# A change to a kernel

A Trainium2 kernel in raw Bass for eight cores. Each change is traced through the code before it is run; then its result is given, and at the end why.

## The inputs

From the reference program:

~~~python
kernel_name = 'mk_sandwich_d1_jaxref_2048_b9e46c'
def setup_inputs(seed: int = 0):
    np.random.seed(seed)
    _w = jnp.asarray
    def _L0_attn_setup():
        import jax, jax.numpy as jnp
        import numpy as np
        B, N, E, H = (1, 4096, 2048, 16)
        D = E // H
        DEGREE = 4
        LN_EPS = 1e-05
        ROPE_BASE = 10000.0
        def rope_cos_sin(n, d):
            inv_freq = 1.0 / ROPE_BASE ** (jnp.arange(0, d, 2, dtype=jnp.float32) / d)
            t = jnp.arange(n, dtype=jnp.float32)[:, None] * inv_freq[None, :]
            return (jnp.cos(t), jnp.sin(t))
        def apply_rope(x, cos, sin):
            x1, x2 = jnp.split(x, 2, axis=-1)
            c = cos[None, :, None, :]
            s = sin[None, :, None, :]
            return jnp.concatenate([x1 * c - x2 * s, x1 * s + x2 * c], axis=-1)
        def layernorm(x, scale, bias, eps=LN_EPS):
            m = jnp.mean(x, axis=-1, keepdims=True)
            v = jnp.var(x, axis=-1, keepdims=True)
            return (x - m) * jax.lax.rsqrt(v + eps) * scale + bias
        def polynomial_attention(q, k, v, degree, is_causal):
            a = jnp.einsum('bhnd,bhmd->bhnm', q, k) ** degree
            if is_causal:
                a = jnp.tril(a)
            denom = jnp.sum(a, axis=-1, keepdims=True)
            return jnp.einsum('bhnm,bhmd->bhnd', a / denom, v)
        key = jax.random.key(seed)
        k0, k1, k2 = jax.random.split(key, 3)
        x = jax.random.normal(k0, (B, N, E), dtype=jnp.float32)
        w_qkv = jax.random.normal(k1, (E, 3 * E), dtype=jnp.float32) * (1.0 / np.sqrt(E))
        w_out = jax.random.normal(k2, (E, E), dtype=jnp.float32) * (1.0 / np.sqrt(E))
        ln_scale = jnp.ones((D,), dtype=jnp.float32)
        ln_bias = jnp.zeros((D,), dtype=jnp.float32)
        return {'x': x, 'w_qkv': w_qkv, 'w_out': w_out, 'ln_scale': ln_scale, 'ln_bias': ln_bias}
    _L0_attn_in = _L0_attn_setup()
    def _L0_ffn_setup():
        import jax, jax.numpy as jnp
        import numpy as np
        def binarize_weight(w):
            alpha = jnp.mean(jnp.abs(w), axis=tuple(range(1, w.ndim)), keepdims=True)
            bw = jnp.where(w >= 0, 1.0, -1.0) * alpha
            return jax.lax.stop_gradient(bw - w) + w
        key = jax.random.key(seed)
        k1, k2, k3 = jax.random.split(key, 3)
        in_features, out_features = (2048, 2048)
        x = jax.random.normal(k1, (8, 2048, in_features), dtype=jnp.float32)
        std = np.sqrt(2.0 / out_features).astype(np.float32)
        weight = jax.random.normal(k2, (out_features, in_features), dtype=jnp.float32) * std
        bias = jax.random.normal(k3, (out_features,), dtype=jnp.float32) * 0.01
        return {'x': x, 'weight': weight, 'bias': bias}
    _L0_ffn_in = _L0_ffn_setup()
    _d = {
        "L0_attn_x": _L0_attn_in["x"],
        "L0_attn_w_qkv": _L0_attn_in["w_qkv"],
        "L0_attn_w_out": _L0_attn_in["w_out"],
        "L0_attn_ln_scale": _L0_attn_in["ln_scale"],
        "L0_attn_ln_bias": _L0_attn_in["ln_bias"],
        "L0_ffn_weight": _L0_ffn_in["weight"],
        "L0_ffn_bias": _L0_ffn_in["bias"],
    }
    _x0 = _d["L0_attn_x"]
    _d["L0_attn_x"] = jax.random.normal(jax.random.fold_in(jax.random.key(seed), 1), (8, 2048, 2048), dtype=_x0.dtype)
    del _x0
    return _d
~~~

## The kernel

This version passes the check below. Parts that the changes do not touch are left out, as marked.

~~~python
import contextlib
import numpy as np
import ml_dtypes
import concourse.bass as bass
import concourse.mybir as mybir
from concourse.ap import AP
# ... lines 7 to 12 stand in the diff
N = 2048
E = 2048
H = 16
D = 128
MC = 16
KC = 16
# ... lines 19 to 24 stand in the diff
    t = np.arange(N, dtype=np.float32)[:, None] * inv[None, :]
    cos = np.cos(t).astype(np.float32)
    sin = np.sin(t).astype(np.float32)
# ... lines 28 to 38 left out
    def wait_ge(self, sem, value):
        if value > self.top.get(sem.name, 0):
            self.eng.wait_ge(sem, value)
            self.top[sem.name] = value
# ... lines 43 to 85 left out
def build_nc():
    nc = bass.Bass("TRN2", target_bir_lowering=False)
    xh = nc.dram_tensor("xb", [N, E], F32, kind="ExternalInput")
    wqkv = nc.dram_tensor("wqkv", [E, 3 * E], F32, kind="ExternalInput")
# ... lines 90 to 105 stand in the diff
            return TE(nc.semaphore(name))
# ... lines 107 to 116 stand in the diff
        with contextlib.ExitStack() as sA:
            TA = sA.enter_context
            CT = TA(nc.sbuf_tensor("CT", [128, MC * 128], BF16))
# ... lines 120 to 123 left out
            OUTH = [TA(nc.sbuf_tensor(f"OUTH{i}", [128, N], BF16)) for i in range(2)]
            AFM = [TA(nc.sbuf_tensor(f"AFM{i}", [128, N], BF16)) for i in range(2)]
# ... lines 126 to 132 stand in the diff
            T2 = [TA(nc.sbuf_tensor(f"T2{i}", [128, 256], F32)) for i in range(2)]
            SUMS = TA(nc.sbuf_tensor("SUMS", [128, 32], F32))
            SS = TA(nc.sbuf_tensor("SS", [128, 32], F32))
# ... lines 136 to 139 left out
            QN = TA(nc.sbuf_tensor("QN", [128, MC * 256], BF16))
            P4S = [TA(nc.sbuf_tensor(f"P4S{i}", [128, 128], F32)) for i in range(4)]
            QFM = [TA(nc.sbuf_tensor(f"QFM{i}", [128, N], BF16)) for i in range(2)]
# ... lines 143 to 186 stand in the diff
        d_w = [[sem(f"d_w{i}_{k}") for k in range(3)] for i in range(2)]
        d_qk = [sem(f"d_qk{k}") for k in range(2)]
# ... lines 189 to 241 stand in the diff
            v.tensor_scalar(S[:, b0 + 2:b0 + 3], S[:, b0:b0 + 1], cp(C_I2048), None,
                            AOT.mult, AOT.bypass).then_inc(stp, 1)
            v.tensor_scalar(S[:, b0 + 3:b0 + 4], S[:, b0 + 1:b0 + 2], cp(C_I2048), None,
                            AOT.mult, AOT.bypass).then_inc(stp, 1)
            w.wait_ge(stp, base + 1)
            v.tensor_tensor(S[:, b0 + 4:b0 + 5], S[:, b0 + 2:b0 + 3],
                            S[:, b0 + 2:b0 + 3], AOT.mult).then_inc(stp, 1)
            w.wait_ge(stp, base + 3)
            v.tensor_tensor(S[:, b0 + 4:b0 + 5], S[:, b0 + 3:b0 + 4],
                            S[:, b0 + 4:b0 + 5], AOT.subtract).then_inc(stp, 1)
            w.wait_ge(dev, nth + 1)
            v.reciprocal(S[:, b0 + 6:b0 + 7], S[:, b0 + 5:b0 + 6]).then_inc(stp, 1)
            w.wait_ge(stp, base + 5)
        def ln_root_s(w, s, S, b0, stp, base, dev):
            w.wait_ge(stp, base + 4)
            s.activation(S[:, b0 + 5:b0 + 6], S[:, b0 + 4:b0 + 5], ACTF.Sqrt,
                         bias=cp(C_EPS)).then_inc(dev, 1)
        def pv_unit_t(w, t, h, i, j):
            u = unit(h, i, j)
            par = h % 2
# ... lines 262 to 279 left out
        def tensor_program(t):
            w = Seen(t)
            for kind, h, a, b in steps():
                if kind == "qkv":
# ... lines 284 to 288 left out
                    for kc in range(KC):
                        mm = t.matmul(
# ... lines 291 to 295 left out
                elif kind == "s":
                    i, j = a, b
                    par, u = h % 2, unit(h, i, j)
# ... lines 299 to 306 left out
                        pv_unit_t(w, t, h, i, j - LAG)
                elif kind == "end":
# ... lines 309 to 343 stand in the diff
                             (C_I2048, 1.0 / 2048.0), (C_EPS, EPS),
                             (C_TWO, 2.0), (C_ONE, 1.0)]:
                v.memset(CP[:, col:col + 1], val).then_inc(consts, 1)
# ... lines 347 to 359 stand in the diff
                v.tensor_scalar(LNC[b][:], XB[b][:], XS[:, 2:3], XS[:, 6:7],
                                AOT.subtract, AOT.mult).then_inc(lnc, 1)
# ... lines 362 to 368 stand in the diff
                    m, n = a, h * 16 + a
                    b = m % 2
                    w.wait_ge(pq, n + 1)
                    v.tensor_tensor(T1[b][:], PQ[b][:, 0:256],
                                    AP(CT, m * 128, [[MC * 128, 128], [0, 2], [1, 128]]),
                                    AOT.mult).then_inc(t1s, 1)
# ... lines 375 to 419 left out
                elif kind == "end":
# ... lines 421 to 427 left out
                    w.wait_ge(d_at[par], 16 * (h // 2))
                    for sub in range(4):
                        blk = i * 4 + sub
                        bank, off = sub // 2, 256 * (sub % 2)
                        v.tensor_scalar(OUTH[par][:, blk * 128:(blk + 1) * 128],
                                        PV[bank][:, off:off + 128],
                                        RINV[par][:, blk:blk + 1], None,
                                        AOT.mult, AOT.bypass).then_inc(oh, 1)
                elif kind == "fwsign":
# ... lines 437 to 496 stand in the diff
            for c in range(MC):
                ln_root_s(w, s, XS, 0, xst, 7 * c + 2, xsd)
            w.wait_ge(d_gam, 16)
            w.wait_ge(d_bet, 16)
            for kind, h, a, bb in steps():
                par = h % 2
                if kind == "qkv":
                    m, n = a, h * 16 + a
                    w.wait_ge(hst, 5 * h)
                    for k in range(2):
# ... lines 507 to 510 left out
                        s.activation(P4S[col % 4][:], QR[:, o:o + 128], ACTF.Square,
                                     accum_out=SS[:, col:col + 1]).then_inc(sq, 1)
# ... lines 513 to 515 left out
                elif kind == "final":
                    for k, fm in ((0, QFM), (1, KFM)):
                        w.wait_ge(d_qk[k], 16 * (h + 1))
                        s.activation(fm[par][:], fm[par][:], ACTF.Identity, bias=BET[:],
                                     scale=GAM[:]).then_inc(qf, 1)
                elif kind == "s":
# ... lines 522 to 529 left out
                    s.activation(S4B[u % 6][:, 0:nj], S2B[u % 4][:, 0:nj],
                                 ACTF.Square).then_inc(s4, 1)
                elif kind == "end":
# ... lines 533 to 535 left out
                    s.activation(RINV[par][:, i * 4:i * 4 + 4], DEN[par][:, i * 4:i * 4 + 4],
                                 ACTF.Ln).then_inc(lnd, 1)
                    w.wait_ge(lnd, 4 * h + i + 1)
# ... lines 539 to 600 stand in the diff
                        ).then_inc(d_st, 16)
            g.dma_start(out=TRI[:], in_=trih.ap()).then_inc(d_tri, 16)
# ... lines 603 to 606 left out
            for kind, h, a, b in steps():
                par = h % 2
                if kind == "wload":
                    w.wait_ge(pq, 16 * (h - 1))
                    for k, off in enumerate((h * 128, E + h * 128, 2 * E + h * 128)):
                        g.dma_start(out=AP(WH[par], k * 128,
                                           [[KC * 384, 128], [384, 16], [1, 128]]),
                                    in_=AP(wqkv, off, [[3 * E, 128], [3 * E * 128, 16],
# ... lines 615 to 698 stand in the diff
                b = c % 2
                w.wait_ge(lnc, c + 1)
                y.dma_start_transpose(
                    AP(LNXT, c * 128, [[KC * N, 128], [N, 16], [1, 128]]),
                    AP(LNC[b], 0, [[E, 128], [128, 16], [1, 128]])).then_inc(d_xt[b], 16)
            for kind, h, a, b in steps():
                par = h % 2
                if kind == "final":
                    w.wait_ge(qn, 32 * (h + 1))
                    w.wait_ge(ps, 40 * (h - 1))
                    for k, fm in ((0, QFM), (1, KFM)):
                        y.dma_start_transpose(
                            AP(fm[par], 0, [[N, 128], [128, 16], [1, 128]]),
                            QN[:, k * N:(k + 1) * N]).then_inc(d_qk[k], 16)
                elif kind == "spill":
                    w.wait_ge(oh, 16 * (h + 1))
                    w.wait_ge(d_as[par], 16 * (h // 2))
                    y.dma_start_transpose(
# ... lines 717 to 759 stand in the diff
            tensor_program(t)
        @block.vector
# ... lines 762 to 774 left out
def kernel(L0_attn_x, L0_attn_w_qkv, L0_attn_w_out, L0_attn_ln_scale,
# ... lines 776 to 781 left out
    base = {
        "wqkv": np.ascontiguousarray(np.asarray(L0_attn_w_qkv, np.float32)),
# ... lines 784 to 790 stand in the diff
    in_maps = [dict(base, xb=np.ascontiguousarray(x[b])) for b in range(8)]
    res = run_bass_kernel_spmd(nc, in_maps, core_ids=list(range(8)))
    return np.stack([np.asarray(res.results[b]["out"], np.float32)
                     for b in range(8)], axis=0)
~~~

## The check

Each version is built for the chip and then run in the instruction-level simulator with its race detector on. The run must end, and the outputs must be finite and agree with the reference within bounds. A version can fail by a data race, a semaphore race, a deadlock, NaN or inf, wrong values, a read of memory that it has not written, or a refusal by the build. The simulator fills memory that was never written with NaN and refuses most reads of bytes that still belong to an earlier tile.

## Change 1, to the kernel above

~~~diff
--- before.py
+++ after.py
@@ -7,6 +7,7 @@
 from concourse.bass_utils import run_bass_kernel_spmd
 F32 = mybir.dt.float32
 BF16 = mybir.dt.bfloat16
+FP8 = mybir.dt.float8e4
 AOT = mybir.AluOpType
 ACTF = mybir.ActivationFunctionType
 AX = mybir.AxisListType
@@ -19,6 +20,7 @@
 NB = 4
 EPS = 1e-5
 LAG = 4
+BLAG = 2
 SHIFT = 3
 def host_consts():
     inv = 1.0 / (10000.0 ** (np.arange(0, D, 2, dtype=np.float32) / D))
@@ -90,16 +92,14 @@
     wout = nc.dram_tensor("wout", [E, E], F32, kind="ExternalInput")
     gam = nc.dram_tensor("gam", [D], F32, kind="ExternalInput")
     bet = nc.dram_tensor("bet", [D], F32, kind="ExternalInput")
-    fw = nc.dram_tensor("fw", [E, E], F32, kind="ExternalInput")
+    fwt = nc.dram_tensor("fwt", [E, E], F32, kind="ExternalInput")
     fb = nc.dram_tensor("fb", [E], F32, kind="ExternalInput")
     ctabh = nc.dram_tensor("ctab", [N, D], BF16, kind="ExternalInput")
     stabh = nc.dram_tensor("stab", [N, D], BF16, kind="ExternalInput")
     trih = nc.dram_tensor("tri", [128, 128], BF16, kind="ExternalInput")
     out_h = nc.dram_tensor("out", [N, E], F32, kind="ExternalOutput")
-    attnt_h = nc.dram_tensor("attnt_sc", [E, N], BF16, kind="Internal")
-    out1_h = nc.dram_tensor("out1_sc", [N, E], F32, kind="Internal")
-    lnx2t_h = nc.dram_tensor("lnx2t_sc", [E, N], BF16, kind="Internal")
-    swt_h = nc.dram_tensor("swt_sc", [E, N], BF16, kind="Internal")
+    attn_h = nc.dram_tensor("attn_sc", [MC, 128, H, 128], BF16, kind="Internal")
+    sgn_h = nc.dram_tensor("sgn_sc", [E, E], FP8, kind="Internal")
     with contextlib.ExitStack() as top:
         TE = top.enter_context
         def sem(name):
@@ -107,10 +107,9 @@
         LNXT = TE(nc.sbuf_tensor("LNXT", [128, KC * N], BF16))
         GAM = TE(nc.sbuf_tensor("GAM", [128, 1], F32))
         BET = TE(nc.sbuf_tensor("BET", [128, 1], F32))
-        BIASF = TE(nc.sbuf_tensor("BIASF", [128, 16], F32))
         CP = TE(nc.sbuf_tensor("CP", [128, 8], F32))
-        ALPHA = TE(nc.sbuf_tensor("ALPHA", [128, 16], F32))
-        ALPHACC = TE(nc.sbuf_tensor("ALPHACC", [128, 16], F32))
+        ACC = TE(nc.sbuf_tensor("ACC", [128, E], F32))
+        ONE = TE(nc.sbuf_tensor("ONE", [128, 128], F32))
         C_ZERO, C_I128, C_I2048, C_EPS, C_TWO, C_ONE = 0, 1, 2, 3, 4, 5
         def cp(col):
             return CP[:, col:col + 1]
@@ -126,7 +125,6 @@
             XB = [TA(nc.sbuf_tensor(f"XB{i}", [128, E], F32)) for i in range(2)]
             LNC = [TA(nc.sbuf_tensor(f"LNC{i}", [128, E], BF16)) for i in range(2)]
             XS = TA(nc.sbuf_tensor("XS", [128, 8], F32))
-            SCR = TA(nc.sbuf_tensor("SCR", [128, E], BF16))
             WH = [TA(nc.sbuf_tensor(f"WH{i}", [128, KC * 384], BF16)) for i in range(2)]
             QR = TA(nc.sbuf_tensor("QR", [128, MC * 256], F32))
             T1 = [TA(nc.sbuf_tensor(f"T1{i}", [128, 256], F32)) for i in range(2)]
@@ -143,44 +141,40 @@
             KFM = [TA(nc.sbuf_tensor(f"KFM{i}", [128, N], BF16)) for i in range(2)]
             VPAD = [TA(nc.sbuf_tensor(f"VPAD{i}", [128, MC * 129], BF16))
                     for i in range(2)]
-            S2B = [TA(nc.sbuf_tensor(f"S2B{i}", [128, 512], BF16)) for i in range(4)]
             S4B = [TA(nc.sbuf_tensor(f"S4B{i}", [128, 512], BF16)) for i in range(6)]
             PQ = [TA(nc.psum_tensor(f"PQ{i}", [128, 512], F32)) for i in range(2)]
             PS = [TA(nc.psum_tensor(f"PS{i}", [128, 512], F32)) for i in range(4)]
             PV = [TA(nc.psum_tensor(f"PV{i}", [128, 512], F32)) for i in range(2)]
             XB0B = XB[0].bitcast(BF16)
             XB1B = XB[1].bitcast(BF16)
+            S2B = [XB1B[:, i * 512:(i + 1) * 512] for i in range(4)]
+            XB0E = XB[0].bitcast(FP8)
+            XB0U = XB[0].bitcast(mybir.dt.uint16)
+            XB1U = XB[1].bitcast(mybir.dt.uint16)
         with contextlib.ExitStack() as sB:
             TB = sB.enter_context
-            ATK = [TB(nc.sbuf_tensor(f"ATK{i}", [128, KC * 512], BF16))
-                   for i in range(2)]
-            XB2 = [TB(nc.sbuf_tensor(f"XB2{i}", [128, E], F32)) for i in range(4)]
-            APJT = [TB(nc.sbuf_tensor(f"APJT{i}", [128, 512], BF16))
-                    for i in range(4)]
-            APJ = [TB(nc.sbuf_tensor(f"APJ{i}", [128, 4 * E], BF16))
-                   for i in range(2)]
-            SCB = TB(nc.sbuf_tensor("SCB", [128, E], BF16))
-            O1 = [TB(nc.sbuf_tensor(f"O1{i}", [128, E], F32)) for i in range(2)]
-            LN2C = [TB(nc.sbuf_tensor(f"LN2C{i}", [128, E], BF16))
-                    for i in range(2)]
-            L2F = [TB(nc.sbuf_tensor(f"L2F{i}", [128, KC * 128], BF16))
-                   for i in range(2)]
-            BS = TB(nc.sbuf_tensor("BS", [128, 32], F32))
-            PB = [TB(nc.psum_tensor(f"PB{i}", [128, 512], F32)) for i in range(4)]
-        with contextlib.ExitStack() as sC:
-            TC = sC.enter_context
-            LX = [TC(nc.sbuf_tensor(f"LX{i}", [128, KC * 512], BF16))
-                  for i in range(2)]
-            YTT = [TC(nc.sbuf_tensor(f"YTT{i}", [128, 512], BF16))
-                   for i in range(4)]
-            YTM = [TC(nc.sbuf_tensor(f"YTM{i}", [128, 4 * E], BF16))
-                   for i in range(2)]
-            O1R = [TC(nc.sbuf_tensor(f"O1R{i}", [128, E], F32)) for i in range(4)]
-            OC = [TC(nc.sbuf_tensor(f"OC{i}", [128, E], F32)) for i in range(2)]
-            SCC = TC(nc.sbuf_tensor("SCC", [128, E], BF16))
-            CS = TC(nc.sbuf_tensor("CS", [128, 32], F32))
-            PC = [TC(nc.psum_tensor(f"PC{i}", [128, 512], F32)) for i in range(4)]
+            SW = TB(nc.sbuf_tensor("SW", [128, KC * E], FP8))
+            X = [TB(nc.sbuf_tensor(f"X{i}", [128, E], F32)) for i in range(5)]
+            Y = TB(nc.sbuf_tensor("Y", [128, E], F32))
+            ALPHB = TB(nc.sbuf_tensor("ALPHB", [128, E], F32))
+            JUNK = TB(nc.sbuf_tensor("JUNK", [128, E], BF16))
+            LN2C = [TB(nc.sbuf_tensor(f"LN2C{i}", [128, E], BF16)) for i in range(2)]
+            L2F = [TB(nc.sbuf_tensor(f"L2F{i}", [128, E], BF16)) for i in range(3)]
+            AT = [TB(nc.sbuf_tensor(f"AT{i}", [128, H * 128], BF16)) for i in range(3)]
+            BST = TB(nc.sbuf_tensor("BST", [128, 24], F32))
+            OST = TB(nc.sbuf_tensor("OST", [128, 24], F32))
+            BM = [TB(nc.sbuf_tensor(f"BM{i}", [128, 8], F32)) for i in range(5)]
+            OM = [TB(nc.sbuf_tensor(f"OM{i}", [128, 8], F32)) for i in range(2)]
+            CM = [TB(nc.sbuf_tensor(f"CM{i}", [128, 8], F32)) for i in range(2)]
+            PB = TB(nc.psum_tensor("PB", [128, E], F32))
+            PC = TB(nc.psum_tensor("PC", [128, E], F32))
         d_gam, d_bet, d_bias = sem("d_gam"), sem("d_bet"), sem("d_bias")
+        d_sw = sem("d_sw")
+        d_wo = [sem(f"d_wo{i}") for i in range(4)]
+        d_ar = [sem(f"d_ar{i}") for i in range(3)]
+        d_xr = [sem(f"d_xr{i}") for i in range(5)]
+        d_l2 = [sem(f"d_l2{i}") for i in range(3)]
+        d_out = [sem(f"d_out{i}") for i in range(5)]
         d_ct, d_st, d_tri = sem("d_ct"), sem("d_st"), sem("d_tri")
         d_x = [sem(f"d_x{i}") for i in range(2)]
         d_xt = [sem(f"d_xt{i}") for i in range(2)]
@@ -189,53 +183,35 @@
         d_at = [sem(f"d_at{i}") for i in range(2)]
         d_as = [sem(f"d_as{i}") for i in range(2)]
         d_fw = [sem(f"d_fw{i}") for i in range(2)]
-        d_ft, d_fs = sem("d_ft"), sem("d_fs")
-        d_wo, d_sw = sem("d_wo"), sem("d_sw")
-        d_atk = [sem(f"d_atk{i}") for i in range(2)]
-        d_xb2 = [sem(f"d_xb2{i}") for i in range(4)]
-        d_pjt = [sem(f"d_pjt{i}") for i in range(4)]
-        d_o1 = [sem(f"d_o1{i}") for i in range(2)]
-        d_l2t = [sem(f"d_l2t{i}") for i in range(2)]
-        d_l2s = [sem(f"d_l2s{i}") for i in range(2)]
-        d_lx = [sem(f"d_lx{i}") for i in range(2)]
-        d_o1r = [sem(f"d_o1r{i}") for i in range(4)]
-        d_yt = [sem(f"d_yt{i}") for i in range(4)]
-        d_out = [sem(f"d_out{i}") for i in range(2)]
+        d_fs = [sem(f"d_fs{i}") for i in range(2)]
         consts, ones = sem("consts"), sem("ones")
         xst, xsd, lnc = sem("xst"), sem("xsd"), sem("lnc")
         pq, t1s, t2s, vp, qr = sem("pq"), sem("t1s"), sem("t2s"), sem("vp"), sem("qr")
         sq, hst, hsd, qn, qf = sem("sq"), sem("hst"), sem("hsd"), sem("qn"), sem("qf")
         ps, s2, s4, tri, pvd = sem("ps"), sem("s2"), sem("s4"), sem("tri"), sem("pvd")
         den, lnd, rin, oh = sem("den"), sem("lnd"), sem("rin"), sem("oh")
-        sg, alr, ala, alf = sem("sg"), sem("alr"), sem("ala"), sem("alf")
-        pb, apt, bsum, bst, bsd = sem("pb"), sem("apt"), sem("bsum"), sem("bst"), sem("bsd")
-        o1w, o1x, l2c = sem("o1w"), sem("o1x"), sem("l2c")
-        pc, ytt, csum, cst, csd = sem("pc"), sem("ytt"), sem("csum"), sem("cst"), sem("csd")
-        ocw, ocx = sem("ocw"), sem("ocx")
+        sg, absd, ala = sem("sg"), sem("absd"), sem("ala")
+        pal, alb = sem("pal"), sem("alb")
+        pb, pc = sem("pb"), sem("pc")
+        bst, bag, bsd, brc, bnm = sem("bst"), sem("bag"), sem("bsd"), sem("brc"), sem("bnm")
+        o1, ost, oag, osd, orc, l2c = (sem("o1"), sem("ost"), sem("oag"), sem("osd"),
+                                       sem("orc"), sem("l2c"))
+        mul, yb, ysq, cst, csd, xsh, fin = (sem("mul"), sem("yb"), sem("ysq"), sem("cst"),
+                                            sem("csd"), sem("xsh"), sem("fin"))
         def stage_a_over(w):
             w.wait_ge(pvd, 640)
             w.wait_ge(oh, 256)
             w.wait_ge(ala, 16)
             w.wait_ge(d_as[0], 128)
             w.wait_ge(d_as[1], 128)
-            w.wait_ge(d_fs, 256)
-        def stage_b_over(w):
-            w.wait_ge(pb, 64)
-            w.wait_ge(l2c, 16)
-            w.wait_ge(d_l2s[0], 128)
-            w.wait_ge(d_l2s[1], 128)
-            w.wait_ge(d_o1[0], 128)
-            w.wait_ge(d_o1[1], 128)
-        def b_steps():
-            for tb in range(4):
-                yield ("load", tb, 0)
-                for s_ in range(16):
-                    yield ("mm", tb, s_)
-                    if tb >= 1 and s_ % 4 == 3:
-                        yield ("rows", tb - 1, s_ // 4)
-                        yield ("next", tb, s_ // 4)
-            for cl in range(4):
-                yield ("rows", 3, cl)
+            w.wait_ge(d_fs[0], 128)
+            w.wait_ge(d_fs[1], 128)
+        def row_steps():
+            for c in range(MC + BLAG):
+                if c < MC:
+                    yield ("proj", c)
+                if c >= BLAG:
+                    yield ("ffn", c - BLAG)
         def ln_smalls_v(w, v, S, b0, stp, base, dev, nth, ready):
             for s, value in ready:
                 w.wait_ge(s, value)
@@ -309,35 +285,42 @@
                     for j in range(max(0, b - LAG), b):
                         pv_unit_t(w, t, h, a, j)
             stage_a_over(w)
-            w.wait_ge(d_wo, 16)
-            for kind, tb, s_ in b_steps():
-                if kind == "mm":
-                    n = tb * 16 + s_
-                    w.wait_ge(d_atk[tb % 2], 16 * (tb // 2 + 1))
-                    w.wait_ge(apt, n - 3)
-                    for kc in range(KC):
-                        mm = t.matmul(
-                            PB[n % 4][:],
-                            LNXT[:, kc * N + s_ * 128:kc * N + s_ * 128 + 128],
-                            ATK[tb % 2][:, kc * 512:(kc + 1) * 512],
-                            start=(kc == 0), stop=(kc == KC - 1))
-                    mm.then_inc(pb, 1)
-            stage_b_over(w)
-            w.wait_ge(d_sw, 16)
-            for kind, tb, s_ in b_steps():
-                if kind == "mm":
-                    n = tb * 16 + s_
-                    w.wait_ge(d_lx[tb % 2], 16 * (tb // 2 + 1))
-                    w.wait_ge(ytt, n - 3)
-                    for kc in range(KC):
-                        mm = t.matmul(
-                            PC[n % 4][:],
-                            LNXT[:, kc * N + s_ * 128:kc * N + s_ * 128 + 128],
-                            LX[tb % 2][:, kc * 512:(kc + 1) * 512],
-                            start=(kc == 0), stop=(kc == KC - 1))
-                    mm.then_inc(pc, 1)
+            for nb in range(4):
+                mm = t.matmul(PC[:, nb * 512:(nb + 1) * 512], ONE[:],
+                              ACC[:, nb * 512:(nb + 1) * 512], start=True, stop=True)
+            mm.then_inc(pal, 1)
+            for kind, c in row_steps():
+                if kind == "proj":
+                    w.wait_ge(d_ar[c % 3], 16 * (c // 3 + 1))
+                    w.wait_ge(o1, c)
+                    for nb in range(4):
+                        w.wait_ge(d_wo[nb], 16)
+                        for kc in range(KC):
+                            mm = t.matmul(
+                                PB[:, nb * 512:(nb + 1) * 512],
+                                AT[c % 3][:, kc * 128:(kc + 1) * 128],
+                                LNXT[:, kc * N + nb * 512:kc * N + (nb + 1) * 512],
+                                start=(kc == 0), stop=(kc == KC - 1))
+                        mm.then_inc(pb, 1)
+                else:
+                    w.wait_ge(d_l2[c % 3], 16 * (c // 3 + 1))
+                    w.wait_ge(alb, 1)
+                    w.wait_ge(d_sw, 16)
+                    for nb in range(4):
+                        w.wait_ge(mul, 4 * (c - 1) + nb + 1)
+                        for kc in range(KC):
+                            mm = t.matmul(
+                                PC[:, nb * 512:(nb + 1) * 512],
+                                L2F[c % 3][:, kc * 128:(kc + 1) * 128],
+                                SW[:, kc * E + nb * 512:kc * E + (nb + 1) * 512],
+                                start=(kc == 0), stop=(kc == KC - 1))
+                        mm.then_inc(pc, 1)
         def wc_plane(kc):
             return XB0B[:, 0:E] if kc % 2 == 0 else XB1B[:, E:2 * E]
+        def bits_plane(kc):
+            return XB0U[:, 0:E] if kc % 2 == 0 else XB1U[:, E:2 * E]
+        def sg_plane(kc):
+            return XB0E[:, 2 * E + (kc % 2) * E:2 * E + (kc % 2 + 1) * E]
         def vector_program(v):
             w = Seen(v)
             for col, val in [(C_ZERO, 0.0), (C_I128, 1.0 / 128.0),
@@ -347,13 +330,14 @@
             for i in range(2):
                 v.memset(AP(VPAD[i], 128, [[MC * 129, 128], [129, 16], [1, 1]]),
                          1.0).then_inc(ones, 1)
-            v.memset(ALPHACC[:], 0.0).then_inc(ones, 1)
+            v.memset(ACC[:], 0.0).then_inc(ones, 1)
+            v.memset(ONE[:], 1.0).then_inc(ones, 1)
             w.wait_ge(consts, 6)
             for c in range(MC):
                 b = c % 2
                 w.wait_ge(d_x[b], 16 * (c // 2 + 1))
                 v.tensor_reduce(XS[:, 0:1], XB[b][:], AX.X, AOT.add).then_inc(xst, 1)
-                v.scalar_tensor_tensor(SCR[:], XB[b][:], cp(C_ZERO), XB[b][:], AOT.add,
+                v.scalar_tensor_tensor(QN[:, 0:E], XB[b][:], cp(C_ZERO), XB[b][:], AOT.add,
                                        AOT.mult, accum_out=XS[:, 1:2]).then_inc(xst, 1)
                 ln_smalls_v(w, v, XS, 0, xst, 7 * c + 2, xsd, c, [(xst, 7 * c + 2)])
                 w.wait_ge(d_xt[b], 16 * (c // 2))
@@ -362,7 +346,7 @@
             w.wait_ge(d_ct, 16)
             w.wait_ge(d_st, 16)
             w.wait_ge(d_tri, 16)
-            w.wait_ge(ones, 3)
+            w.wait_ge(ones, 4)
             for kind, h, a, bb in steps():
                 par = h % 2
                 if kind == "qkv":
@@ -437,60 +421,87 @@
                     kc = h
                     wpl = wc_plane(kc)
                     w.wait_ge(d_fw[kc % 2], 16 * (kc // 2 + 1))
-                    w.wait_ge(d_ft, 16 * kc)
-                    v.tensor_scalar(XB1B[:, 0:E], wpl, cp(C_ZERO), None, AOT.is_ge,
-                                    AOT.bypass).then_inc(sg, 1)
-                    w.wait_ge(sg, 2 * kc + 1)
-                    v.tensor_scalar(XB1B[:, 0:E], XB1B[:, 0:E], cp(C_TWO), cp(C_ONE),
-                                    AOT.mult, AOT.subtract).then_inc(sg, 1)
-                    v.tensor_reduce(ALPHA[:], AP(wpl.tensor, wpl.offset,
-                                                 [[2 * E, 128], [128, 16], [1, 128]]),
-                                    AX.X, AOT.add,
-                                    apply_absolute_value=True).then_inc(alr, 1)
-                    w.wait_ge(alr, kc + 1)
+                    w.wait_ge(d_fs[kc % 2], 16 * (kc // 2))
+                    v.tensor_scalar(sg_plane(kc), wpl, 0.0, 0.5, AOT.is_ge, AOT.subtract,
+                                    saturate=False).then_inc(sg, 1)
+                    w.wait_ge(sg, kc + 1)
+                    v.tensor_scalar(bits_plane(kc), bits_plane(kc), 0x7FFF, None,
+                                    AOT.bitwise_and, AOT.bypass).then_inc(absd, 1)
+                    w.wait_ge(absd, kc + 1)
                     w.wait_ge(ala, kc)
-                    v.tensor_tensor(ALPHACC[:], ALPHACC[:], ALPHA[:],
-                                    AOT.add).then_inc(ala, 1)
-            w.wait_ge(ala, 16)
-            v.tensor_scalar(ALPHA[:], ALPHACC[:], cp(C_I2048), None, AOT.mult,
-                            AOT.bypass).then_inc(alf, 1)
+                    v.tensor_tensor(ACC[:], wpl, ACC[:], AOT.add).then_inc(ala, 1)
             stage_a_over(w)
-            for kind, tb, cl in b_steps():
-                if kind != "rows":
-                    continue
-                tbb, c, b0 = tb % 2, tb * 4 + cl, cl * 8
-                cb = c % 2
-                ln_smalls_v(w, v, BS, b0, bst, 10 * c, bsd, 2 * c, [(bsum, 3 * c + 2)])
-                w.wait_ge(d_o1[cb], 16 * (c // 2))
-                v.tensor_scalar(O1[cb][:], APJ[tbb][:, cl * E:(cl + 1) * E],
-                                BS[:, b0 + 2:b0 + 3], BS[:, b0 + 6:b0 + 7],
-                                AOT.subtract, AOT.mult).then_inc(o1w, 1)
-                w.wait_ge(o1w, c + 1)
-                w.wait_ge(d_xb2[c % 4], 16 * (c // 4 + 1))
-                v.scalar_tensor_tensor(O1[cb][:], O1[cb][:], cp(C_ZERO), XB2[c % 4][:],
-                                       AOT.add, AOT.add,
-                                       accum_out=BS[:, b0:b0 + 1]).then_inc(o1x, 1)
-                ln_smalls_v(w, v, BS, b0, bst, 10 * c + 5, bsd, 2 * c + 1,
-                            [(o1x, c + 1), (bsum, 3 * c + 3)])
-                w.wait_ge(d_l2t[cb], 16 * (c // 2))
-                v.tensor_scalar(LN2C[cb][:], O1[cb][:], BS[:, b0 + 2:b0 + 3],
-                                BS[:, b0 + 6:b0 + 7], AOT.subtract,
-                                AOT.mult).then_inc(l2c, 1)
-            stage_b_over(w)
-            for kind, tb, cl in b_steps():
-                if kind != "rows":
-                    continue
-                tbb, c, b0 = tb % 2, tb * 4 + cl, cl * 8
-                cb = c % 2
-                ln_smalls_v(w, v, CS, b0, cst, 5 * c, csd, c, [(csum, 2 * c + 2)])
-                w.wait_ge(d_out[cb], 16 * (c // 2))
-                v.tensor_scalar(OC[cb][:], YTM[tbb][:, cl * E:(cl + 1) * E],
-                                CS[:, b0 + 2:b0 + 3], CS[:, b0 + 6:b0 + 7],
-                                AOT.subtract, AOT.mult).then_inc(ocw, 1)
-                w.wait_ge(ocw, c + 1)
-                w.wait_ge(d_o1r[c % 4], 16 * (c // 4 + 1))
-                v.tensor_tensor(OC[cb][:], OC[cb][:], O1R[c % 4][:],
-                                AOT.add).then_inc(ocx, 1)
+            w.wait_ge(pal, 1)
+            v.tensor_scalar(ALPHB[:], PC[:], 2.0 / 2048.0, None, AOT.mult,
+                            AOT.bypass).then_inc(alb, 1)
+            w.wait_ge(alb, 1)
+            for kind, c in row_steps():
+                if kind == "proj":
+                    bm, om, x = BM[c % 5], OM[c % 2], X[c % 5]
+                    for nb in range(4):
+                        w.wait_ge(pb, 4 * c + nb + 1)
+                        w.wait_ge(bag, c)
+                        v.bn_stats(BST[:, nb * 6:nb * 6 + 6],
+                                   PB[:, nb * 512:(nb + 1) * 512]).then_inc(bst, 1)
+                    w.wait_ge(bst, 4 * (c + 1))
+                    w.wait_ge(xsh, c - 4)
+                    v.bn_aggr(bm[:, 0:2], BST[:]).then_inc(bag, 1)
+                    w.wait_ge(bsd, c + 1)
+                    v.reciprocal(bm[:, 3:4], bm[:, 2:3]).then_inc(brc, 1)
+                    w.wait_ge(brc, c + 1)
+                    w.wait_ge(d_xr[c % 5], 16 * (c // 5 + 1))
+                    v.scalar_tensor_tensor(x[:], PB[:], bm[:, 3:4], x[:], AOT.mult,
+                                           AOT.add).then_inc(o1, 1)
+                    v.tensor_scalar(bm[:, 4:5], bm[:, 0:1], bm[:, 3:4], -1.0, AOT.mult,
+                                    AOT.mult).then_inc(bnm, 1)
+                    w.wait_ge(o1, c + 1)
+                    w.wait_ge(oag, c)
+                    for nb in range(4):
+                        v.bn_stats(OST[:, nb * 6:nb * 6 + 6],
+                                   x[:, nb * 512:(nb + 1) * 512]).then_inc(ost, 1)
+                    w.wait_ge(ost, 4 * (c + 1))
+                    v.bn_aggr(om[:, 0:2], OST[:]).then_inc(oag, 1)
+                    w.wait_ge(osd, c + 1)
+                    v.reciprocal(om[:, 3:4], om[:, 2:3]).then_inc(orc, 1)
+                    w.wait_ge(orc, c + 1)
+                    w.wait_ge(d_l2[(c - 2) % 3], 16 * ((c - 2) // 3 + 1))
+                    v.tensor_scalar(LN2C[c % 2][:], x[:], om[:, 0:1], om[:, 3:4],
+                                    AOT.subtract, AOT.mult).then_inc(l2c, 1)
+                else:
+                    bm, cm, x = BM[c % 5], CM[c % 2], X[c % 5]
+                    w.wait_ge(d_bias, 16)
+                    for nb in range(4):
+                        w.wait_ge(pc, 4 * c + nb + 1)
+                        w.wait_ge(fin, c)
+                        v.tensor_tensor(Y[:, nb * 512:(nb + 1) * 512],
+                                        PC[:, nb * 512:(nb + 1) * 512],
+                                        ALPHB[:, nb * 512:(nb + 1) * 512],
+                                        AOT.mult).then_inc(mul, 1)
+                    w.wait_ge(mul, 4 * (c + 1))
+                    v.scalar_tensor_tensor(Y[:], Y[:], 0.0, ACC[:], AOT.add, AOT.add,
+                                           accum_out=cm[:, 0:1]).then_inc(yb, 1)
+                    w.wait_ge(yb, c + 1)
+                    v.tensor_scalar(cm[:, 4:5], cm[:, 0:1], 1.0 / 2048.0, None, AOT.mult,
+                                    AOT.bypass).then_inc(cst, 1)
+                    w.wait_ge(cst, 6 * c + 1)
+                    v.tensor_tensor(cm[:, 5:6], cm[:, 4:5], cm[:, 4:5],
+                                    AOT.mult).then_inc(cst, 1)
+                    w.wait_ge(cst, 6 * c + 2)
+                    w.wait_ge(ysq, c + 1)
+                    v.scalar_tensor_tensor(cm[:, 2:3], cm[:, 1:2], 1.0 / 2048.0, cm[:, 5:6],
+                                           AOT.mult, AOT.subtract).then_inc(cst, 1)
+                    w.wait_ge(csd, c + 1)
+                    v.reciprocal(cm[:, 3:4], cm[:, 6:7]).then_inc(cst, 1)
+                    w.wait_ge(cst, 6 * c + 4)
+                    v.tensor_scalar(cm[:, 5:6], cm[:, 4:5], cm[:, 3:4], -1.0, AOT.mult,
+                                    AOT.mult).then_inc(cst, 1)
+                    w.wait_ge(cst, 6 * c + 5)
+                    w.wait_ge(bnm, c + 1)
+                    v.tensor_tensor(cm[:, 7:8], cm[:, 5:6], bm[:, 4:5],
+                                    AOT.add).then_inc(cst, 1)
+                    w.wait_ge(xsh, c + 1)
+                    v.scalar_tensor_tensor(x[:], Y[:], cm[:, 3:4], x[:], AOT.mult,
+                                           AOT.add).then_inc(fin, 1)
         def scalar_program(s):
             w = Seen(s)
             w.wait_ge(consts, 6)
@@ -539,62 +550,33 @@
                     s.activation(RINV[par][:, i * 4:i * 4 + 4], RINV[par][:, i * 4:i * 4 + 4],
                                  ACTF.Exp, scale=-1.0).then_inc(rin, 1)
             stage_a_over(w)
-            for kind, tb, q in b_steps():
-                tbb = tb % 2
-                if kind == "mm":
-                    n = tb * 16 + q
-                    w.wait_ge(pb, n + 1)
-                    w.wait_ge(d_pjt[n % 4], 16 * (n // 4))
-                    s.activation(APJT[n % 4][:], PB[n % 4][:], ACTF.Identity).then_inc(apt, 1)
-                elif kind == "rows":
-                    cl, c, b0 = q, tb * 4 + q, q * 8
-                    for k in range(4):
-                        w.wait_ge(d_pjt[k], 16 * 4 * (tb + 1))
-                    w.wait_ge(l2c, c - 3)
-                    w.wait_ge(bsum, 3 * c)
-                    s.activation(SCB[:], APJ[tbb][:, cl * E:(cl + 1) * E], ACTF.Identity,
-                                 accum_out=BS[:, b0:b0 + 1]).then_inc(bsum, 1)
-                    w.wait_ge(bsum, 3 * c + 1)
-                    s.activation(SCB[:], APJ[tbb][:, cl * E:(cl + 1) * E], ACTF.Square,
-                                 accum_out=BS[:, b0 + 1:b0 + 2]).then_inc(bsum, 1)
-                    ln_root_s(w, s, BS, b0, bst, 10 * c, bsd)
-                    w.wait_ge(o1x, c + 1)
-                    w.wait_ge(bsum, 3 * c + 2)
-                    s.activation(SCB[:], O1[c % 2][:], ACTF.Square,
-                                 accum_out=BS[:, b0 + 1:b0 + 2]).then_inc(bsum, 1)
-                    ln_root_s(w, s, BS, b0, bst, 10 * c + 5, bsd)
-            stage_b_over(w)
-            w.wait_ge(alf, 1)
-            w.wait_ge(d_bias, 16)
-            for kind, tb, q in b_steps():
-                tbb = tb % 2
-                if kind == "mm":
-                    n, s_ = tb * 16 + q, q
-                    w.wait_ge(pc, n + 1)
-                    w.wait_ge(d_yt[n % 4], 16 * (n // 4))
-                    s.activation(YTT[n % 4][:], PC[n % 4][:], ACTF.Identity,
-                                 bias=BIASF[:, s_:s_ + 1],
-                                 scale=ALPHA[:, s_:s_ + 1]).then_inc(ytt, 1)
-                elif kind == "rows":
-                    cl, c, b0 = q, tb * 4 + q, q * 8
-                    for k in range(4):
-                        w.wait_ge(d_yt[k], 16 * 4 * (tb + 1))
-                    w.wait_ge(ocw, c - 3)
-                    w.wait_ge(csum, 2 * c)
-                    s.activation(SCC[:], YTM[tbb][:, cl * E:(cl + 1) * E], ACTF.Identity,
-                                 accum_out=CS[:, b0:b0 + 1]).then_inc(csum, 1)
-                    w.wait_ge(csum, 2 * c + 1)
-                    s.activation(SCC[:], YTM[tbb][:, cl * E:(cl + 1) * E], ACTF.Square,
-                                 accum_out=CS[:, b0 + 1:b0 + 2]).then_inc(csum, 1)
-                    ln_root_s(w, s, CS, b0, cst, 5 * c, csd)
+            for kind, c in row_steps():
+                if kind == "proj":
+                    bm, om = BM[c % 5], OM[c % 2]
+                    w.wait_ge(bag, c + 1)
+                    s.activation(bm[:, 2:3], bm[:, 1:2], ACTF.Sqrt,
+                                 bias=cp(C_EPS)).then_inc(bsd, 1)
+                    w.wait_ge(oag, c + 1)
+                    s.activation(om[:, 2:3], om[:, 1:2], ACTF.Sqrt,
+                                 bias=cp(C_EPS)).then_inc(osd, 1)
+                else:
+                    cm, x = CM[c % 2], X[c % 5]
+                    w.wait_ge(yb, c + 1)
+                    w.wait_ge(ysq, c)
+                    s.activation(JUNK[:], Y[:], ACTF.Square,
+                                 accum_out=cm[:, 1:2]).then_inc(ysq, 1)
+                    w.wait_ge(cst, 6 * c + 3)
+                    s.activation(cm[:, 6:7], cm[:, 2:3], ACTF.Sqrt,
+                                 bias=cp(C_EPS)).then_inc(csd, 1)
+                    w.wait_ge(cst, 6 * c + 6)
+                    s.activation(x[:], x[:], ACTF.Identity,
+                                 bias=cm[:, 7:8]).then_inc(xsh, 1)
         def gpsimd_program(g):
             w = Seen(g)
             g.dma_start(out=GAM[:], in_=AP(gam, 0, [[1, 128], [1, 1]]),
                         allow_slow_non_contiguous=True).then_inc(d_gam, 16)
             g.dma_start(out=BET[:], in_=AP(bet, 0, [[1, 128], [1, 1]]),
                         allow_slow_non_contiguous=True).then_inc(d_bet, 16)
-            g.dma_start(out=BIASF[:], in_=AP(fb, 0, [[1, 128], [128, 16]]),
-                        allow_slow_non_contiguous=True).then_inc(d_bias, 16)
             g.dma_start(out=CT[:], in_=AP(ctabh, 0, [[128, 128], [128 * 128, 16], [1, 128]])
                         ).then_inc(d_ct, 16)
             g.dma_start(out=ST[:], in_=AP(stabh, 0, [[128, 128], [128 * 128, 16], [1, 128]])
@@ -615,84 +597,61 @@
                                                        [1, 128]])).then_inc(d_w[par][k], 16)
                 elif kind == "spill":
                     w.wait_ge(d_at[par], 16 * (h // 2 + 1))
-                    g.dma_start(out=attnt_h[h * 128:(h + 1) * 128, :],
-                                in_=AFM[par][:]).then_inc(d_as[par], 16)
+                    g.dma_start(out=AP(attn_h, h * 128,
+                                       [[H * 128, 128], [128 * H * 128, 16], [1, 128]]),
+                                in_=AP(AFM[par], 0, [[N, 128], [128, 16], [1, 128]])
+                                ).then_inc(d_as[par], 16)
                 elif kind == "fwload":
                     kc = h
                     w.wait_ge(lnc, 16)
                     w.wait_ge(ala, kc - 1)
                     g.dma_start(out=wc_plane(kc),
-                                in_=AP(fw, kc * 128, [[E, 128], [E * 128, 16], [1, 128]])
+                                in_=fwt[kc * 128:(kc + 1) * 128, :]
                                 ).then_inc(d_fw[kc % 2], 16)
                 elif kind == "fwsign":
                     kc = h
-                    w.wait_ge(d_ft, 16 * (kc + 1))
-                    g.dma_start(out=swt_h[kc * 128:(kc + 1) * 128, :],
-                                in_=XB0B[:, E:2 * E]).then_inc(d_fs, 16)
+                    w.wait_ge(sg, kc + 1)
+                    g.dma_start(out=sgn_h[kc * 128:(kc + 1) * 128, :],
+                                in_=sg_plane(kc)).then_inc(d_fs[kc % 2], 16)
                 elif kind == "wout":
                     w.wait_ge(pq, 256)
-                    g.dma_start(out=AP(LNXT, 0, [[KC * N, 128], [N, 16], [1, N]]),
-                                in_=AP(wout, 0, [[E, 128], [E * 128, 16], [1, E]])
-                                ).then_inc(d_wo, 16)
+                    for nb in range(4):
+                        g.dma_start(out=AP(LNXT, nb * 512, [[KC * N, 128], [N, 16], [1, 512]]),
+                                    in_=AP(wout, nb * 512, [[E, 128], [E * 128, 16], [1, 512]])
+                                    ).then_inc(d_wo[nb], 16)
             stage_a_over(w)
-            for c in range(4):
-                g.dma_start(out=XB2[c][:], in_=xh[c * 128:(c + 1) * 128, :]
-                            ).then_inc(d_xb2[c], 16)
-            for kind, tb, q in b_steps():
-                if kind == "load":
-                    if tb == 0:
-                        g.dma_start(out=ATK[0][:],
-                                    in_=AP(attnt_h, 0, [[N, 128], [N * 128, 16], [1, 512]])
-                                    ).then_inc(d_atk[0], 16)
-                    if tb < 3:
-                        nt = tb + 1
-                        w.wait_ge(pb, 16 * (nt - 1))
-                        g.dma_start(out=ATK[nt % 2][:],
-                                    in_=AP(attnt_h, nt * 512,
-                                           [[N, 128], [N * 128, 16], [1, 512]])
-                                    ).then_inc(d_atk[nt % 2], 16)
-                elif kind == "rows":
-                    c = tb * 4 + q
-                    cb = c % 2
-                    w.wait_ge(o1x, c + 1)
-                    g.dma_start(out=out1_h[c * 128:(c + 1) * 128, :], in_=O1[cb][:]
-                                ).then_inc(d_o1[cb], 16)
-                    w.wait_ge(d_l2t[cb], 16 * (c // 2 + 1))
-                    g.dma_start(out=AP(lnx2t_h, c * 128, [[N, 128], [N * 128, 16], [1, 128]]),
-                                in_=L2F[cb][:]).then_inc(d_l2s[cb], 16)
-                elif kind == "next":
-                    c = tb * 4 + q
-                    w.wait_ge(o1x, c - 3)
-                    g.dma_start(out=XB2[c % 4][:], in_=xh[c * 128:(c + 1) * 128, :]
-                                ).then_inc(d_xb2[c % 4], 16)
-            stage_b_over(w)
-            g.dma_start(out=AP(LNXT, 0, [[KC * N, 128], [N, 16], [1, N]]),
-                        in_=AP(swt_h, 0, [[N, 128], [N * 128, 16], [1, N]])
+            for c in range(3):
+                g.dma_start(out=AT[c][:], in_=AP(attn_h, c * 128 * H * 128,
+                                                 [[H * 128, 128], [1, H * 128]])
+                            ).then_inc(d_ar[c], 16)
+                g.dma_start(out=X[c][:], in_=xh[c * 128:(c + 1) * 128, :]
+                            ).then_inc(d_xr[c], 16)
+            g.dma_start(out=AP(SW, 0, [[KC * E, 128], [E, 16], [1, E]]),
+                        in_=AP(sgn_h, 0, [[E, 128], [E * 128, 16], [1, E]])
                         ).then_inc(d_sw, 16)
-            g.dma_start(out=LX[0][:], in_=AP(lnx2t_h, 0, [[N, 128], [N * 128, 16], [1, 512]])
-                        ).then_inc(d_lx[0], 16)
-            for c in range(4):
-                g.dma_start(out=O1R[c][:], in_=out1_h[c * 128:(c + 1) * 128, :]
-                            ).then_inc(d_o1r[c], 16)
-            for kind, tb, q in b_steps():
-                if kind == "load" and tb < 3:
-                    nt = tb + 1
-                    w.wait_ge(pc, 16 * (nt - 1))
-                    g.dma_start(out=LX[nt % 2][:],
-                                in_=AP(lnx2t_h, nt * 512, [[N, 128], [N * 128, 16], [1, 512]])
-                                ).then_inc(d_lx[nt % 2], 16)
-                elif kind == "rows":
-                    c = tb * 4 + q
-                    w.wait_ge(ocx, c + 1)
-                    g.dma_start(out=out_h[c * 128:(c + 1) * 128, :], in_=OC[c % 2][:]
-                                ).then_inc(d_out[c % 2], 16)
-                elif kind == "next":
-                    c = tb * 4 + q
-                    w.wait_ge(ocx, c - 3)
-                    g.dma_start(out=O1R[c % 4][:], in_=out1_h[c * 128:(c + 1) * 128, :]
-                                ).then_inc(d_o1r[c % 4], 16)
-            w.wait_ge(d_out[0], 128)
-            w.wait_ge(d_out[1], 128)
+            for c in (3, 4):
+                g.dma_start(out=X[c][:], in_=xh[c * 128:(c + 1) * 128, :]
+                            ).then_inc(d_xr[c], 16)
+            w.wait_ge(pal, 1)
+            g.dma_start(out=ACC[:], in_=AP(fb, 0, [[0, 128], [1, E]])).then_inc(d_bias, 16)
+            for kind, c in row_steps():
+                if kind == "proj":
+                    if c + 3 < MC:
+                        n = c + 3
+                        w.wait_ge(pb, 4 * (c + 1))
+                        g.dma_start(out=AT[n % 3][:], in_=AP(attn_h, n * 128 * H * 128,
+                                                             [[H * 128, 128], [1, H * 128]])
+                                    ).then_inc(d_ar[n % 3], 16)
+                else:
+                    w.wait_ge(fin, c + 1)
+                    g.dma_start(out=out_h[c * 128:(c + 1) * 128, :], in_=X[c % 5][:]
+                                ).then_inc(d_out[c % 5], 16)
+                    if c + 5 < MC:
+                        w.wait_ge(d_out[c % 5], 16 * (c // 5 + 1))
+                        g.dma_start(out=X[c % 5][:], in_=xh[(c + 5) * 128:(c + 6) * 128, :]
+                                    ).then_inc(d_xr[c % 5], 16)
+            for k in range(5):
+                w.wait_ge(d_out[k], 16 * len(range(k, MC, 5)))
         def sync_program(y):
             w = Seen(y)
             for c in range(MC):
@@ -717,43 +676,14 @@
                         AP(AFM[par], 0, [[N, 128], [128, 16], [1, 128]]),
                         AP(OUTH[par], 0, [[N, 128], [128, 16], [1, 128]])
                     ).then_inc(d_at[par], 16)
-                elif kind == "fwsign":
-                    kc = h
-                    w.wait_ge(sg, 2 * kc + 2)
-                    w.wait_ge(d_fs, 16 * kc)
-                    y.dma_start_transpose(
-                        AP(XB0B, E, [[2 * E, 128], [128, 16], [1, 128]]),
-                        XB1B[:, 0:E]).then_inc(d_ft, 16)
             stage_a_over(w)
-            for kind, tb, q in b_steps():
-                tbb = tb % 2
-                if kind == "mm":
-                    n = tb * 16 + q
-                    w.wait_ge(apt, n + 1)
-                    w.wait_ge(o1w, 4 * (tb - 1))
-                    y.dma_start_transpose(
-                        AP(APJ[tbb], q * 128, [[4 * E, 128], [E, 4], [1, 128]]),
-                        AP(APJT[n % 4], 0, [[512, 128], [128, 4], [1, 128]])
-                    ).then_inc(d_pjt[n % 4], 16)
-                elif kind == "rows":
-                    c = tb * 4 + q
-                    cb = c % 2
-                    w.wait_ge(l2c, c + 1)
-                    w.wait_ge(d_l2s[cb], 16 * (c // 2))
-                    y.dma_start_transpose(
-                        AP(L2F[cb], 0, [[KC * 128, 128], [128, 16], [1, 128]]),
-                        AP(LN2C[cb], 0, [[E, 128], [128, 16], [1, 128]])
-                    ).then_inc(d_l2t[cb], 16)
-            stage_b_over(w)
-            for kind, tb, q in b_steps():
-                if kind == "mm":
-                    n = tb * 16 + q
-                    w.wait_ge(ytt, n + 1)
-                    w.wait_ge(ocw, 4 * (tb - 1))
-                    y.dma_start_transpose(
-                        AP(YTM[tb % 2], q * 128, [[4 * E, 128], [E, 4], [1, 128]]),
-                        AP(YTT[n % 4], 0, [[512, 128], [128, 4], [1, 128]])
-                    ).then_inc(d_yt[n % 4], 16)
+            for c in range(MC):
+                w.wait_ge(l2c, c + 1)
+                w.wait_ge(pc, 4 * (c - 2))
+                y.dma_start_transpose(
+                    AP(L2F[c % 3], 0, [[KC * 128, 128], [128, 16], [1, 128]]),
+                    AP(LN2C[c % 2], 0, [[E, 128], [128, 16], [1, 128]])
+                ).then_inc(d_l2[c % 3], 16)
         block = TE(nc.Block())
         @block.tensor
         def _(t):
@@ -784,7 +714,7 @@
         "wout": np.ascontiguousarray(np.asarray(L0_attn_w_out, np.float32)),
         "gam": np.ascontiguousarray(np.asarray(L0_attn_ln_scale, np.float32)),
         "bet": np.ascontiguousarray(np.asarray(L0_attn_ln_bias, np.float32)),
-        "fw": np.ascontiguousarray(np.asarray(L0_ffn_weight, np.float32)),
+        "fwt": np.ascontiguousarray(np.asarray(L0_ffn_weight, np.float32).T),
         "fb": np.ascontiguousarray(np.asarray(L0_ffn_bias, np.float32)),
         "ctab": consts["ctab"], "stab": consts["stab"], "tri": consts["tri"],
     }
~~~

### Trace

1. The hunks in order.
 - FP8 and BLAG=2 are added.
 - DRAM: `fwt` replaces `fw`; `attn_h` and `sgn_h` replace four scratches.
 - Top SBUF: ACC and ONE come in; BIASF, ALPHA and ALPHACC go.
 - Stage A: SCR goes (QN is the scratch); S2B becomes views of XB[1]; FP8 and uint16 views appear.
 - Stages B and C merge: SW, X×5, Y, L2F×3, AT×3, PB and PC of four banks each.
 - Semaphores, `stage_a_over` and `row_steps` are rewritten.
 - All five engine programs follow; the host transposes the FFN weight.

2. Space, stage B.
 - Top: LNXT 65536, ACC 8192, ONE 512, small 40, so 74280 bytes.
 - Stage: SW 32768, X 40960, Y 8192, ALPHB 8192, JUNK 4096, LN2C 8192, L2F 12288, AT 12288, small 480, so 127456.
 - The total is 201736, against about 212992 usable by the Trainium skill's SBUF page.
 - Stage A gains 8704 and loses 4096+4096+192, net 320 bytes. Its full total includes left-out lines, so it cannot be formed.
 - PB and PC take 16 KiB, all eight banks.

3. Do the views in XB overlap?
 - `wc_plane` is bytes 0–4095 of XB0 (even) and 4096–8191 of XB1 (odd).
 - `sg_plane` is XB0 bytes 4096–6143 and 6144–8191.
 - S2B is XB1 bytes 0–4095, and `bits_plane` covers the weight planes exactly.
 - All are disjoint. S2B's writer is left out, but scores need QFM, hence every LNXT transpose, hence lnc 16, after the last XB read.
 - QN's scratch use precedes its real use.

4. The weight loop, kc=0, 1, 2, 15.
 - Load kc waits `ala, kc - 1`; at kc=2 that is 1, so plane 0 has been consumed.
 - Vector writes signs after d_fs[kc%2] ≥ 16*(kc//2); at kc=2 that is 16, store 0 landed.
 - The AND waits for sg kc+1, so the sign read precedes the in-place change. ACC's add waits for absd kc+1 and ala kc.
 - Could gpsimd and vector block each other? Load kc needs vector kc-2, which needs store kc-4, earlier on gpsimd. No cycle.
 - kc=15 leaves ala 16 and d_fs 128 each, matching `stage_a_over`.
 - 0x7FFF clears the bf16 sign; the Trainium skill's page on DVE scalar operands says bit-vector mode passes raw bits.

5. Arithmetic of alpha.
 - ACC[p,o] sums |fwt[kc*128+p,o]|; ONE sums partitions on every output row; the factor is 2/2048.
 - Signs are ±0.5, exact in fp8, so the factor 2 cancels.
 - ACC and ONE are memset, and vector waits for `ones, 4` (two VPAD, ACC, ONE) before any ala.
 - The four matmuls fill one PC bank each. `pal` is on the last, and TensorE matmuls complete in order.
 - The bias DMA overwrites ACC after pal 1; yb is preceded by d_bias 16.

6. Attention layout.
 - AFM[d, c*128+t] goes to offset h*128 + d*2048 + c*262144 + t, so attn_h[c,d,h,t].
 - AT[c%3] reads 2048 contiguous elements per d; slice kc is [d,t] for head kc, matched with wout rows kc*128+d in LNXT.
 - The reads follow d_as 128 on both semaphores.
 - wout lands after pq 256 in four column groups, each with its own `d_wo`.

7. Tensor order: proj0, proj1, proj2, ffn0, proj3, ffn1, …, proj15, ffn13, ffn14, ffn15.
 - proj(c) waits for o1 c, after vector's last PB read. bn_stats on bank nb waits for pb 4c+nb+1, and tensor then writes only other banks.
 - ffn(c), bank nb, waits for mul 4(c-1)+nb+1; at c=0 these are -3..0, covered by alb 1; at c=1, 1..4; at c=15, 57..60.
 - No bank conflict follows.

8. Rings.
 - AT[n%3] for n=3 waits for pb 4, row 0 finished.
 - L2F at c=3 waits for pc 4, which is ffn0; at c=15, pc 52, which is ffn12.
 - LN2C at c=2 waits for d_l2[0] ≥ 16; at c=0, (-2)//3+1 is 0.
 - X[0] reloads row 5 after fin 1 and d_out[0] 16; proj5 waits for d_xr[0] 32.
 - No two DMAs are in flight on one of these semaphores: the predecessor's completion is implied each time. Final d_out counts are 64 for k=0 and 48 otherwise.

9. Vector and scalar handshake at c=0.
 - proj: bst 4, bag 1, bsd 1, brc 1, o1 1, ost 4, oag 1, osd 1, orc 1, l2c 1. Scalar waits for bag then oag, the same order.
 - ffn: mul 4, yb 1, ysq 1, cst 1 to 3, csd 1, cst 4 to 6, xsh 1, fin 1.
 - cst has six increments per row, as the base 6c assumes; at c=15 it runs 91 to 96.
 - bm is rewritten at c after xsh c-4, the fifth-previous row. Y is rewritten after fin c, which lies behind ysq c.
 - Dependent vector reads each have a wait: bm[:,3] by brc, om[:,3] by orc, cm[:,5] by cst 6c+5.

10. Does the deferred mean give wrong values?
 - x holds PB·r + x without -m·r; a constant per row does not alter the second normalisation.
 - `cm[:, 7:8]` is -my·ry - m·r, added by scalar, then Y·ry is added. The sum is the required output.
 - Is scalar's in-place x write ordered after vector's LN2C read? It waits for cst 6c+6, behind pc, behind d_l2, behind l2c c+1.

11. Operands and stage change.
 - Each two-tensor vector op has at most one PSUM input; each PSUM matmul output is one bank.
 - The bf16-by-fp8 matmul is not fp32 mixing; the Trainium skill does not say whether the two operands may differ, nor does it describe the builder's `saturate`.
 - Casting loads are on gpsimd. Transposes remain only on sync, 2-byte.
 - All engines call `stage_a_over` before touching aliased memory.

12. Forecast: no fault follows from the printed lines. The riskiest access is the x update split over vector and scalar, closed by `w.wait_ge(cst, 6 * c + 6)` and `w.wait_ge(xsh, c + 1)`. What remains is the build's view of the fp8 operands and stage A's 320 bytes.

Verdict before the run: it passes the check (chance of passing: 82 in 100).

### Result

The version passed the check. It also gave the right result on a Trainium2 chip.

## Why change 1 passed

A near version deadlocked:

~~~text
DeadlockException: Deadlock detected!
simulate(): machine quiescent with 5 timeline(s) still parked — deadlock:
  Core 0: PL waits for an instruction of its own.
  Core 0: PL is stuck at I-21839 (EventSemaphore, just before kernel.py:643): d_out0 (Sem119) is 0 and must be >= 16. PL I-21842 (DMACopy, kernel.py:647) would add 16, but comes 3 instructions after this wait, on the same engine; 3 more instructions would add to it.
  Core 0: PE is stuck at I-9573 (EventSemaphore, just before kernel.py:299): d_ar0 (Sem108) is 32 and must be >= 48. PL I-21844 (DMACopy, kernel.py:639) would add 16, but comes 5 instructions after I-21839, where PL is stuck; 3 more instructions would add to it.
[cut]
~~~

From that version to this one:

~~~diff
--- before.py
+++ after.py
@@ -630,4 +630,7 @@
                         in_=AP(sgn_h, 0, [[E, 128], [E * 128, 16], [1, E]])
                         ).then_inc(d_sw, 16)
+            for c in (3, 4):
+                g.dma_start(out=X[c][:], in_=xh[c * 128:(c + 1) * 128, :]
+                            ).then_inc(d_xr[c], 16)
             w.wait_ge(pal, 1)
             g.dma_start(out=ACC[:], in_=AP(fb, 0, [[0, 128], [1, E]])).then_inc(d_bias, 16)
@@ -640,11 +643,12 @@
                                                              [[H * 128, 128], [1, H * 128]])
                                     ).then_inc(d_ar[n % 3], 16)
-                        w.wait_ge(d_out[n % 5], 16 * (n // 5))
-                        g.dma_start(out=X[n % 5][:], in_=xh[n * 128:(n + 1) * 128, :]
-                                    ).then_inc(d_xr[n % 5], 16)
                 else:
                     w.wait_ge(fin, c + 1)
                     g.dma_start(out=out_h[c * 128:(c + 1) * 128, :], in_=X[c % 5][:]
                                 ).then_inc(d_out[c % 5], 16)
+                    if c + 5 < MC:
+                        w.wait_ge(d_out[c % 5], 16 * (c // 5 + 1))
+                        g.dma_start(out=X[c % 5][:], in_=xh[(c + 5) * 128:(c + 6) * 128, :]
+                                    ).then_inc(d_xr[c % 5], 16)
             for k in range(5):
                 w.wait_ge(d_out[k], 16 * len(range(k, MC, 5)))
~~~

The easiest place to break is the reuse of the five X buffers on the gpsimd queue. `row_steps` gives proj 0, proj 1, proj 2, ffn 0, proj 3, and so on, so row 0 is stored only in ffn 0.

The near version reloaded X in the proj branch with `n = c + 3`. At proj 2, n is 5, so the wait is `d_out[0]` ≥ 16. The store that adds that 16 stands in ffn 0, later on the same queue. The message shows this: PL is stuck at I-21839 with d_out0 at 0, and I-21842, 3 instructions later, would add the 16. PE then starves: row 6 needs d_ar0 ≥ 48, and its load I-21844 comes after the stuck wait.

In the passing version the store of row c is issued first. `w.wait_ge(d_out[c % 5], 16 * (c // 5 + 1))` and the reload of row c+5 follow it. Rows 3 and 4 are loaded before the loop, in buffers with no earlier row. The store waits for `fin, c + 1`; ffn c precedes proj c+3 on vector, so row c+5 is not needed for it.

The rule comes from the code and the message: a queue that blocks on a wait cannot reach its own later increment.

The trace in hindsight. Step 8 comes nearest to the deciding point: row 5 reloads X[0] after fin 1 and d_out[0] 16. It did not set down that the store is issued before this wait on the same gpsimd queue, and step 12 named another risk, the split x update. Step 3 rested partly on the left-out S2B writer, and step 2 could not total stage A. The pass settles the build's doubts: stage A fits with its 320 more bytes, and `saturate=False` and the bf16-by-fp8 matmul are accepted. The chip run gave the right result too.

To carry over. When a buffer's reload moves in a software-pipelined loop with a lag, list that queue's steps in order and check that the store whose completion the reload waits for is issued earlier on the queue.
